# A change to a kernel

A Trainium2 kernel in raw Bass. Each change is traced through the code before it is run; then its result is given, and at the end why.

## The inputs

The reference program's inputs, by name, type and shape:

~~~text
x: float32 [4, 256, 256]
ctx_1024: float32 [4, 256, 128]
pos_1xS: int32 [1, 256]
mask_BxS_ik0: int32 [4, 256]
mask_BxS2_bk0: bool [4, 256]
L0_xattn_W_mem: float32 [256, 128]
L0_xattn_W_gate: float32 [256, 512]
L0_xattn_b_gate: float32 [256]
L0_xattn_norm_w: float32 [256]
L1_xattn_ln_in_w: float32 [256]
L1_xattn_ln_post_attn_w: float32 [256]
L1_xattn_ln_post_cross_w: float32 [256]
L1_xattn_v_qkv: float32 [256, 768]
L1_xattn_l_qkv: float32 [256, 768]
L1_xattn_v_dense: float32 [256, 256]
L1_xattn_l_dense: float32 [256, 256]
L1_xattn_cq_w: float32 [256, 128]
L1_xattn_ckv_w: float32 [128, 256]
L1_xattn_cdense_w: float32 [128, 256]
L1_xattn_v_gate: float32 [256, 688]
L1_xattn_v_up: float32 [256, 688]
L1_xattn_v_down: float32 [688, 256]
L1_xattn_l_gate: float32 [256, 688]
L1_xattn_l_up: float32 [256, 688]
L1_xattn_l_down: float32 [688, 256]
L2_xattn_ln_q_g: float32 [256]
L2_xattn_ln_q_b: float32 [256]
L2_xattn_Wq: float32 [256, 1024]
L2_xattn_Wkv: float32 [128, 2048]
L2_xattn_Wo: float32 [1024, 256]
L2_xattn_attn_gate: float32 [1]
L2_xattn_ln_ff_g: float32 [256]
L2_xattn_ln_ff_b: float32 [256]
L2_xattn_W1: float32 [256, 1024]
L2_xattn_W2: float32 [1024, 256]
L2_xattn_ff_gate: float32 [1]
L3_xattn_W_mem: float32 [256, 128]
L3_xattn_W_gate: float32 [256, 512]
L3_xattn_b_gate: float32 [256]
L3_xattn_norm_w: float32 [256]
~~~

## The kernel

This version passes the check below. Parts that the changes do not touch are left out, as marked.

~~~python
from contextlib import ExitStack
from itertools import chain
import numpy as np
import concourse.bass as bass
from concourse import mybir
F32 = mybir.dt.float32
F32R = mybir.dt.float32r
BF16 = mybir.dt.bfloat16
I32 = mybir.dt.int32
U8 = mybir.dt.uint8
ALU = mybir.AluOpType
ACT = mybir.ActivationFunctionType
AX = mybir.AxisListType
P = 128
BATCH, S, D = 4, 256, 256
# ... lines 16 to 18 left out
DC = D // P
# ... lines 20 to 31 left out
SCALE = [16 ** -0.5, 8 ** -0.5, 64 ** -0.5]
# ... lines 33 to 45 left out
def columns(*sizes):
    at = [0]
    for s in sizes:
        at.append(at[-1] + s)
    return at
GM_MEM, GM_GATE, GM_END = columns(D, 2 * DC * D)
(A_VQKV, A_LQKV, A_VDENSE, A_LDENSE, A_CQ, A_CKV, A_CDENSE, A_END) = columns(
    DC * 3 * D, DC * 3 * D, DC * D, DC * D, DC * P, 2 * P, D)
(M_VGATE, M_LGATE, M_VUP, M_LUP, M_END) = columns(*[DC * I_PAD] * 4)
(M_VDOWN, M_LDOWN, M_DOWN_END) = columns(IC * D, (IC - 1) * D)
(Q_WKV, Q_WQ, Q_END) = columns(2 * INNER, DC * INNER)
Q_EARLY = A_VDENSE
(F_WO, F_W1, F_W2, F_END) = columns(NC2 * D, DC * INNER, NC2 * D)
VECTORS = ["L0_xattn_b_gate", "L0_xattn_norm_w", "L1_xattn_ln_in_w", "L1_xattn_ln_post_cross_w",
           "L1_xattn_ln_post_attn_w", "L2_xattn_ln_q_g", "L2_xattn_ln_q_b", "L2_xattn_ln_ff_g",
           "L2_xattn_ln_ff_b", "L3_xattn_b_gate", "L3_xattn_norm_w"]
# ... lines 62 to 68 stand in the diff
(T_COS, T_SIN, T_FAST, T_END) = columns(ST * P, ST * P, R_END)
KB_END = P
class Signal:
    def __init__(self, sem, per_pass):
        self.sem, self.per_pass = sem, per_pass
    def at(self, it, k):
        return self.sem, it * self.per_pass + k
class Steps:
    def __init__(self, engine, raised):
        self.engine, self.raised, self.n = engine, raised, 0
    def done(self, instruction):
        self.n += 1
        instruction.then_inc(self.raised, 1)
        self.engine.wait_ge(self.raised, self.n)
def weave(order, first, second):
    for turn, steps in enumerate(order):
        for _ in range(steps):
# ... lines 86 to 121 stand in the diff
        def sb(name, cols, dt=F32):
            return stack.enter_context(nc.sbuf_tensor(name, [P, cols], dt))
        def signal(name, per_pass=1):
            return Signal(stack.enter_context(nc.semaphore(name)), per_pass)
        gm_w = sb("gm_w", GM_END)
        attn_w = sb("attn_w", A_END)
        ffn_w = sb("ffn_w", M_END)
        vec = sb("vec", VEC_END)
        const = sb("const", K_END)
        constb = sb("constb", KB_END, BF16)
        fast = sb("fast", R_END, F32R)
# ... lines 133 to 142 stand in the diff
        fold_done = signal("fold_done", 2)
        fold_saved = signal("fold_saved", 2)
        pool_waits = signal("pool_waits")
        vec_step = stack.enter_context(nc.semaphore("vec_step"))
        act_step = stack.enter_context(nc.semaphore("act_step"))
        class Lane:
            def __init__(self, t):
                self.t = t
                def s(name, per_pass=1):
                    return signal(f"{name}_{'AB'[t]}", per_pass)
                def m(name, cols, dt=F32):
                    return sb(f"{name}_{'AB'[t]}", cols, dt)
# ... lines 155 to 199 left out
                self.gm_context = s("gm_context", 2)
                self.gm_context_saved = s("gm_context_saved", 2)
# ... lines 202 to 208 stand in the diff
                self.split_v = s("split_v", 3)
                self.split = s("split", 3)
# ... lines 211 to 258 left out
            def chunk(self, tile, c, lo=0, hi=S):
                return tile[:, c * S + lo:c * S + hi]
            def half(self, bank, h, lo=0, hi=S):
                return self.ps[:, bank, h * S + lo:h * S + hi]
# ... lines 263 to 316 left out
        ones = const[:, K_ONES:K_ONES + P]
# ... lines 318 to 334 left out
        def recip(L, a, g):
# ... lines 336 to 340 left out
        def _(sp):
            for L in lanes:
                sp.sem_inc(L.out_in_dram.sem, 16)
            def memory_weights():
                sp.dma_start(gm_first[:, 0:GM_GATE], gm_d[0][:, 0:GM_GATE]).then_inc(weights_in["gm0_mem"].sem, 16)
# ... lines 346 to 348 left out
            def sequence(L, it):
                n = it * LANES + L.t
                sp.dma_start(L.xin[:], x_d[n:n + 1].rearrange("a p n -> (a p) n")).then_inc(L.inputs_in.sem, 16)
            def context(L, it):
                n = it * LANES + L.t
                sp.dma_start(L.ctx[:], ctx_d[n:n + 1].rearrange("a p n -> (a p) n")).then_inc(L.ctx_in.sem, 16)
            def masks(L, it):
                n = it * LANES + L.t
                sp.dma_start(L.expert_i[:], expert_d[n:n + 1].rearrange("a s -> (a s)").partition_broadcast(P))\
                    .then_inc(L.masks_in.sem, 16)
                sp.dma_start(L.keep_col[:], keep_col_d[n:n + 1].bitcast(U8).rearrange("a (p n) -> (a p) n", p=P))\
                    .then_inc(L.masks_in.sem, 16)
                for r in (0, 64):
                    sp.dma_start(L.keep_row[r:r + 1, :], keep_row_d[n:n + 1].bitcast(U8)).then_inc(L.masks_in.sem, 16)
            context(A, 0)
            memory_weights()
            sequence(A, 0)
# ... lines 366 to 374 stand in the diff
            for it in range(PAIRS):
                if it:
                    sp.wait_ge(*A.pv_done.at(it - 1, 16))
# ... lines 378 to 381 left out
                    for L in lanes:
                        sp.wait_ge(*L.q2_done.at(it - 1, 4))
                sp.dma_start(attn_w[:, 0:A_CQ], l1a_d[:, 0:A_CQ]).then_inc(weights_in["l1a"].sem, 16)
                if it == 0:
                    sp.dma_start(attn_w[:, A_CQ:A_END], l1a_d[:, A_CQ:A_END]).then_inc(weights_in["l1c"].sem, 16)
                if it:
                    sp.wait_ge(*B.pv_done.at(it - 1, 16))
                    sequence(B, it)
                    masks(B, it)
                    sp.wait_ge(*A.gm_scores.at(it - 1, 2))
                    context(A, it)
                    for L in lanes:
                        sp.wait_ge(*L.added_done.at(it - 1, 5))
                else:
                    sp.wait_ge(trig_ready.sem, 1)
                sp.dma_start(ffn_w[:], l1m_d).then_inc(weights_in["l1m"].sem, 16)
                if it:
                    sp.wait_ge(*B.gm_scores.at(it - 1, 2))
                    context(B, it)
                else:
                    sp.dma_start(gm_w[:], gm_d[1]).then_inc(weights_in["gm1"].sem, 16)
                for L in lanes:
                    sp.wait_ge(*L.v_done.at(it, 1))
                sp.dma_start(attn_w[:, 0:Q_WQ], l2q_d[:, Q_WQ:Q_END]).then_inc(weights_in["l2kv"].sem, 16)
                sp.dma_start(attn_w[:, Q_WQ:Q_EARLY], l2q_d[:, 0:Q_EARLY - Q_WQ]).then_inc(weights_in["l2q"].sem, 16)
                for L in lanes:
                    sp.wait_ge(*L.added_done.at(it, 1))
                sp.dma_start(attn_w[:, Q_EARLY:Q_END], l2q_d[:, Q_EARLY - Q_WQ:Q_WQ])\
                    .then_inc(weights_in["l2q"].sem, 16)
                for L in lanes:
                    sp.wait_ge(*L.up_done.at(it, IC))
                sp.dma_start(ffn_w[:, 0:F_END], l2f_d).then_inc(weights_in["l2f"].sem, 16)
            for L in lanes:
                sp.wait_ge(L.out_in_dram.sem, 16 + PAIRS * 16)
        @block.gpsimd
        def _(pool):
# ... lines 418 to 420 left out
            def batch(L, it):
                def add_halves(L, block):
                    a, h0, heads = BLOCKS[block]
                    n0 = a * HEADS + h0
                    for i in range(heads):
# ... lines 426 to 430 left out
                        nc.gpsimd.tensor_tensor(L.key_sums(a, i), p[:, 0:S], p[:, S:2 * S], ALU.add)\
# ... lines 432 to 437 left out
                wait(*L.sq_ready.at(it, 1))
# ... lines 439 to 442 left out
            weave(ORDER["POOL"], *(chain(*(batch(L, it) for it in range(PAIRS))) for L in lanes))
        @block.tensor
# ... lines 445 to 458 stand in the diff
                        pe.wait_ge(L.ctx_in.sem, it * 16 + 16)
                        if it == 0:
                            pe.wait_ge(const_in.sem, 48)
# ... lines 462 to 465 left out
                                                   ident)
                    last.then_inc(L.mem_done.sem, 1)
# ... lines 468 to 473 stand in the diff
                    for c in range(DC):
                        last = nc.tensor.transpose(L.half(1, 0, c * P, (c + 1) * P),
# ... lines 476 to 478 left out
                def fold_weights(L, g):
# ... lines 480 to 483 left out
                    for c in range(DC):
                        last = mm(L.half(1, 1), turned[:, c * P:(c + 1) * P],
                                  w(gm_weights(g), GM_GATE, DC + c, 0, D, D), start=(c == 0), stop=(c == DC - 1))
# ... lines 487 to 524 left out
                def gm_gate_of_x(L, g):
                    x = L.xin if g == 0 else L.x
                    pe.wait_ge(*fold_saved.at(fold(it, g), 2))
                    for c in range(DC):
                        for f in range(DC):
                            mm(L.half(1, c), w(gm_weights(g), GM_GATE, f, c * P, (c + 1) * P, D), L.chunk(x, f),
                               start=(c == 0 and f == 0), stop=False, skip_group_check=True)
                        yield
                def gm_gate_and_context(L, g):
                    pe.wait_ge(*L.gm_context_saved.at(it, g + 1))
                    for c in range(DC):
                        last = mm(L.half(1, c), gm_weights(g)[:, GM_FOLD + c * P:GM_FOLD + (c + 1) * P],
# ... lines 537 to 539 left out
                    for c in range(DC):
                        last = mm(L.half(0, c), gm_weights(g)[:, GM_MEM + c * P:GM_MEM + (c + 1) * P],
# ... lines 542 to 549 stand in the diff
                        .then_inc(L.sumsq_done.sem, 1)
                    yield
                def layer_norm_sum(L, n):
                    pe.wait_ge(*L.added.at(it, 3 + n))
                    pe.wait_ge(*L.v_saved.at(it, 6))
                    for c in range(DC):
                        last = mm(L.half(3, 0), ones, L.chunk(L.x, c), start=(c == 0), stop=(c == DC - 1))
                    last.then_inc(L.sum_done.sem, 1)
                    yield
                def product(out, weights, n, width, lo, L):
                    terms = [(i, a, b) for i in range(4) for a, b in ((0, 0), (0, 1), (1, 0))]
                    for t, (i, a, b) in enumerate(terms):
                        at = (n + i) * width + lo
                        last = mm(out, weights(a)[:, at:at + P], L.x_part(i, b), start=(t == 0),
                                  stop=(t == len(terms) - 1))
                    return last
                def self_qkv(L):
                    pe.wait_ge(weights_in["l1a"].sem, it * 16 + 16)
                    pe.wait_ge(*L.split_v.at(it, 1))
                    parts = [(A_VQKV, L.xv, c) for c in range(DC)] + [(A_LQKV, L.xl, c) for c in range(DC)]
                    for m in range(4):
                        for i, (at, src, c) in enumerate(parts):
                            if m == 0 and i == DC:
                                yield
                                pe.wait_ge(*L.split.at(it, 1))
                            last = mm(L.half(m // 2, m % 2), w(attn_w, at, c, m * P, (m + 1) * P, 3 * D),
                                      L.chunk(src, c), start=(i == 0), stop=(i == 3))
# ... lines 577 to 582 stand in the diff
                                      w(attn_w, at, c, 2 * D, 3 * D, 3 * D), start=(i == 0), stop=(i == 3))
                        if kt == ST - 1:
                            last.then_inc(L.v_done.sem, 1)
                        yield
                def rotate_halves(L):
                    pe.wait_ge(*L.qk_saved.at(it, 2))
                    for m in range(4):
                        last = mm(L.half(m // 2, m % 2), rot, L.chunk(L.big, m), start=True, stop=True)
                    last.then_inc(L.rot_done.sem, 1)
                    yield
                def cross_keys_and_values(L):
# ... lines 594 to 596 left out
                    mm(L.half(0, 0), attn_w[:, A_CKV:A_CKV + P], L.ctx[:], start=True, stop=True)                        .then_inc(L.cross_done.sem, 1)
# ... lines 598 to 619 left out
                def stack_self(L):
                    if it == 0:
                        pe.wait_ge(trig_ready.sem, 1)
# ... lines 623 to 782 left out
                def cross_queries(L):
                    pe.wait_ge(*L.normed.at(it, 3))
# ... lines 785 to 842 left out
                def latent_q(L, half):
                    if half == 0:
                        pe.wait_ge(weights_in["l2q"].sem, it * 32 + 32)
                        pe.wait_ge(*L.normed.at(it, 5))
# ... lines 847 to 894 left out
                def gated_memory(g):
                    yield from gm_queries(L, g)
                    yield from gm_scores(L, g)
                    if g == 0 and L.t == 0:
                        yield from fold_weights(L, 0)
                    yield from gm_gate_of_x(L, g)
                    yield from gm_turn(L, g)
                    yield from gm_read(L, g)
                    yield from gm_gate_and_context(L, g)
# ... lines 904 to 906 left out
                    yield from turn_max(L, block)
                if L.t == 0:
# ... lines 909 to 918 stand in the diff
                yield from maxima(0)
                yield from attend(L, 0)
# ... lines 921 to 923 left out
                yield from sum_squares(L, 2)
# ... lines 925 to 929 left out
                yield from sum_squares(L, 3)
# ... lines 931 to 947 left out
                yield from sum_squares(L, 5)
                yield from ffn_up(L)
                yield from ffn_down(L)
                yield from gated_memory(1)
                yield from sum_squares(L, 6)
            weave(ORDER["PE"], *(chain(*(batch(L, it) for it in range(PAIRS))) for L in lanes))
        @block.scalar
        def _(act):
            fn = nc.scalar.activation
            act.dma_start(vec[:], vec_d).then_inc(const_in.sem, 16)
# ... lines 958 to 969 stand in the diff
            def table(name):
                if loaded[0] != name:
                    nc.scalar.preload_act_table_set(name)
                    loaded[0] = name
            def batch(L, it):
                def memory_save(L, g):
                    act.wait_ge(*L.mem_done.at(it, 2 * g + 1))
                    fn(L.chunk(L.big2, 0), L.half(0, 1), ACT.Copy).then_inc(L.mem_saved.sem, 1)
                    yield
                def gm_queries_save(L, g):
                    act.wait_ge(*L.mem_done.at(it, 2 * g + 2))
                    fn(L.chunk(L.big2, 1), L.half(0, 0), ACT.Copy).then_inc(L.mem_saved.sem, 1)
# ... lines 982 to 987 left out
                def folded_save(L, g):
# ... lines 989 to 991 left out
                    fn(gm_weights(g)[:, GM_FOLD:GM_TURNED], L.half(1, 1), ACT.Copy).then_inc(fold_saved.sem, 1)
                    yield
                def gm_exp(L, g):
                    table("natural_log_exp_and_others")
                    act.wait_ge(*L.gm_max.at(it, g + 1))
                    for qt in range(ST):
                        fn(L.chunk(L.big, qt), L.half(2, qt), ACT.Exp, bias=L.stat[:, 2 + qt:3 + qt],
                           scale=D ** -0.5, accum_out=L.stat[:, 4 + qt:5 + qt]).then_inc(L.gm_exp.sem, 1)
                    yield
                def gm_context_save(L, g):
                    act.wait_ge(*L.gm_context.at(it, g + 1))
                    fn(L.chunk(L.xv, 0), L.half(0, 0), ACT.Copy).then_inc(L.gm_context_saved.sem, 1)
                    yield
                def gm_sigmoid(L, g):
                    bg = VEC[["L0_xattn_b_gate", "L3_xattn_b_gate"][g]]
                    table("sigmoid_and_others")
                    act.wait_ge(*L.gate_done.at(it, 2 * g + 1))
                    for c in range(DC):
                        last = fn(L.chunk(L.xl, c), L.half(1, c), ACT.Sigmoid, bias=vec[:, bg + c:bg + c + 1])
# ... lines 1011 to 1021 stand in the diff
                    fn(L.q[:, 0:512], L.xv[:], ACT.Copy)
                    fn(L.q[:, 512:1024], L.xl[:], ACT.Copy).then_inc(L.x_hi.sem, 1)
                    yield
                def xn_hi(L):
                    act.wait_ge(*L.normed.at(it, 6))
                    fn(L.q[:, 0:512], L.xn[:], ACT.Copy).then_inc(L.x_hi.sem, 1)
                    yield
                def w1_hi(L, u):
                    act.wait_ge(weights_in["l2f"].sem, it * 16 + 16)
                    act.wait_ge(*L.scores_t.at(it, 3 * HEADS))
                    fn(L.unit(IC + u, 0).rearrange("p (n i) -> p n i", i=512), w1_unit(u), ACT.Copy)\
# ... lines 1033 to 1048 left out
                def self_hi(L):
                    act.wait_ge(*L.rotated.at(it, 1))
                    fn(L.parts[:, 0:1024], L.big[:, 1024:2048], ACT.Copy).then_inc(L.hi_ready.sem, 1)
                    yield
                def cross_key_hi(L):
                    act.wait_ge(*L.cross_done.at(it, 1))
                    fn(L.chunk(L.cross_parts, 0), L.half(0, 0), ACT.Copy).then_inc(L.hi_ready.sem, 1)
                    yield
                def cross_query_hi(L):
                    act.wait_ge(*L.cross_done.at(it, 2))
                    fn(L.chunk(L.cross_parts, 2), L.half(0, 0), ACT.Copy).then_inc(L.hi_ready.sem, 1)
                    yield
                def stacked_cross_keys(L):
                    act.wait_ge(*L.k_stacked.at(it, 3))
                    fn(L.cross_keys.rearrange("p (n b s) -> p b n s", n=2, b=2),
                       L.ps[:, 1:3, :].rearrange("p b (n s) -> p b n s", n=2), ACT.Copy).then_inc(L.k_saved.sem, 1)
# ... lines 1065 to 1074 left out
                def stacked_cross_queries(L):
                    act.wait_ge(*L.scores_t.at(it, HEADS))
                    act.wait_ge(*L.q_stacked.at(it, 2))
                    for n in range(2):
                        fn(L.q[:, n * 512:(n + 1) * 512].rearrange("p (b s) -> p b s", b=2),
                           L.ps[:, 2 * n:2 * n + 2, 0:S], ACT.Copy).then_inc(L.q_ready.sem, 1)
# ... lines 1081 to 1103 left out
                def max_save(L, block):
                    act.wait_ge(*L.max_turned.at(it, block + 1))
                    fn(L.max_rows[:], L.half(3, 0), ACT.Copy).then_inc(L.max_saved.sem, 1)
                    yield
                def probabilities(L, block):
                    a, h0, heads = BLOCKS[block]
                    tiles = TILES[a]
                    def exps(i):
# ... lines 1112 to 1116 left out
                        dst = L.weights(a, i)
                        if a == LATENT:
                            for kt in range(ST):
                                last = fn(dst[:, (1 - kt) * S:(2 - kt) * S], L.half(i % SCORE_BANKS[a], 1 - kt), ACT.Exp,
                                          bias=L.key_bias[:, kt:kt + 1], scale=SCALE[a])
# ... lines 1122 to 1125 left out
                    def reciprocals(g):
# ... lines 1127 to 1130 left out
                        fn(r, r, ACT.Exp, scale=-1.0).then_inc(L.recip_ready.sem, 1)
# ... lines 1132 to 1142 left out
                def silu(L):
                    for m in range(IC):
# ... lines 1145 to 1151 left out
                        fn(L.probs[0:rows, (m % 2) * 512:(m % 2) * 512 + S], L.half(m % 4, 0)[0:rows],
                           ACT.Silu).then_inc(L.silu_ready.sem, 1)
                        yield
                def gelu(L):
                    for j in range(4):
                        table("gelu_and_others")
                        act.wait_ge(*L.w1_done.at(it, j + 1))
                        fn(L.big[:, j * 512:(j + 1) * 512], L.ps[:, j, :], ACT.Gelu)\
                            .then_inc(L.gelu_ready.sem, 1)
                        yield
                def gated_memory(g):
                    yield from gm_queries_save(L, g)
# ... lines 1164 to 1169 stand in the diff
                    yield from turned_weights_save(L, 0)
# ... lines 1171 to 1179 stand in the diff
                yield from max_save(L, 0)
                yield from probabilities(L, 0)
                yield from cross_key_hi(L)
                yield from stacked_cross_keys(L)
                yield from rstd(L, 2)
# ... lines 1185 to 1191 left out
                yield from rstd(L, 3)
# ... lines 1193 to 1208 left out
                yield from rstd(L, 5)
                yield from xn_hi(L)
                yield from gelu(L)
                yield from gated_memory(1)
                yield from rstd(L, 6)
                act.wait_ge(*L.normed.at(it, 7))
                n = it * LANES + L.t
                act.dma_start(out_d[n:n + 1].rearrange("a p n -> (a p) n"), L.xn[:]).then_inc(L.out_in_dram.sem, 16)
                yield
            weave(ORDER["ACT"], *(chain(*(batch(L, it) for it in range(PAIRS))) for L in lanes))
        @block.vector
        def _(dve):
            tt = nc.vector.tensor_tensor
# ... lines 1222 to 1228 stand in the diff
                last.then_inc(onehot_ready.sem, 1)
                yield
            dve.wait_ge(const_in.sem, 48)
            def lines(tile, n, cols=S):
                return tile.rearrange("p (n s) -> p n s", s=cols)
# ... lines 1234 to 1239 stand in the diff
                    dve.wait_ge(L.masks_in.sem, it * 64 + 64)
                    step.done(ts(L.sq[:, 0:S], L.expert_i[:], 1.0, None, ALU.is_equal))
                    tt(L.is_v[:, 0:S - 1], L.sq[:, 0:S - 1], L.sq[:, 1:S], ALU.mult)
                    nc.vector.memset(L.is_v[:, S - 1:S], 0.0)
                    ts(L.key_bias[:], L.keep_col[:], 0.0, -BIG * SCALE[LATENT], ALU.is_equal, ALU.mult)
                    dve.wait_ge(*L.rows_cleared.at(it, 1))
                    for r in (0, 64):
                        ins = ts(L.mask_row[r:r + 1, :], L.keep_row[r:r + 1, :], 0.0, -BIG, ALU.is_equal, ALU.mult)
                    ins.then_inc(L.masks_ready.sem, 1)
                    yield
                def gm_max(L, g):
                    dve.wait_ge(*L.gm_scores.at(it, g + 1))
                    step.done(nc.vector.tensor_reduce(L.stat[:, 0:2], L.ps[:, 2, :].rearrange(
                        "p (q k) -> p q k", q=ST), AX.X, ALU.max))
                    ts(L.stat[:, 2:4], L.stat[:, 0:2], -D ** -0.5, None, ALU.mult).then_inc(L.gm_max.sem, 1)
                    yield
                def gm_normalise(L, g):
                    dve.wait_ge(*L.gm_exp.at(it, 2 * g + 2))
                    step.done(nc.vector.reciprocal(L.stat[:, 6:8], L.stat[:, 4:6]))
                    for qt in range(ST):
                        last = ts(L.chunk(L.big, qt), L.chunk(L.big, qt), L.stat[:, 6 + qt:7 + qt], None, ALU.mult)
# ... lines 1261 to 1266 left out
                def gm_fuse(L, g):
                    x = L.xin if g == 0 else L.x
# ... lines 1269 to 1286 stand in the diff
                        for c in range(DC):
                            last = ts(L.chunk(dst, c), L.chunk(dst, c), vec[:, at + c:at + c + 1], None, ALU.add)
                    last.then_inc(L.normed.sem, 1)
# ... lines 1290 to 1296 stand in the diff
                        .then_inc(L.split_v.sem, 1)
                    yield
                    dve.wait_ge(*L.split_v.at(it, n))
                    tt(L.xl[:], src, L.xv[:], ALU.subtract).then_inc(L.split.sem, 1)
                    yield
                def x_lo(L):
                    dve.wait_ge(*L.x_hi.at(it, 1))
                    tt(L.q[:, 1024:1536], L.xv[:], L.q[:, 0:512].bitcast(F32), ALU.subtract)
                    tt(L.q[:, 1536:2048], L.xl[:], L.q[:, 512:1024].bitcast(F32), ALU.subtract)\
# ... lines 1306 to 1312 left out
                def w1_lo(L, u):
                    dve.wait_ge(*L.w_hi.at(it, IC + u + 1))
                    hi, lo = (L.unit(IC + u, part).rearrange("p (n i) -> p n i", i=512) for part in range(2))
                    tt(lo, w1_unit(u), hi.bitcast(F32), ALU.subtract).then_inc(L.w_lo.sem, 1)
                    yield
                def up_lo(L, m):
# ... lines 1319 to 1322 left out
                    tt(lo, up_unit(m), hi.bitcast(F32), ALU.subtract).then_inc(L.w_lo.sem, 1)
# ... lines 1324 to 1332 left out
                def rotate(L):
                    if it == 0:
                        dve.wait_ge(trig_ready.sem, 1)
# ... lines 1336 to 1389 left out
                def maxima(L, block, h):
# ... lines 1391 to 1405 left out
                    step.done(nc.vector.tensor_copy(parts[:, :, 0, :], mx))
                    tt(parts[:, :, 1, :], mx, parts[:, :, 0, :], ALU.subtract).then_inc(L.max_split.sem, 1)
                    yield
                def head_outputs(L, block):
                    a, h0, heads = BLOCKS[block]
                    for g in range(h0 // GROUP[a], (h0 + heads) // GROUP[a]):
                        dve.wait_ge(*L.recip_ready.at(it, GROUP_BASE[a] + g + 1))
                        tt(L.chunk(L.big2, g), L.half(value_bank(a, g), 0), recip(L, a, g), ALU.mult)\
                            .then_inc(L.head_out.sem, 1)
                        yield
                def split_context(L):
                    dve.wait_ge(*L.head_out.at(it, 2))
# ... lines 1418 to 1423 stand in the diff
                        last = tt(x, src, x, ALU.add)
                    else:
                        if n == 3:
                            dve.wait_ge(tanh_ready.sem, 1)
                        last = stt(out=x, in0=src, scalar=tanh_gates[:, n - 3:n - 2], in1=x,
                                   op0=ALU.mult, op1=ALU.add)
# ... lines 1430 to 1450 left out
                def centre(L, n):
                    dve.wait_ge(*L.sum_done.at(it, n + 1))
                    for c in range(DC):
                        last = stt(out=L.chunk(L.xl, c), in0=L.half(3, 0), scalar=-1.0 / D, in1=L.chunk(L.x, c),
                                   op0=ALU.mult, op1=ALU.add)
                    step.done(last)
                    yield from square(L, L.xl)
                def gated_memory(g):
                    yield from gm_max(L, g)
                    yield from gm_normalise(L, g)
                    yield from gm_turned_save(L, g)
                    if g == 0:
                        yield from masks(L)
                    yield from gm_fuse(L, g)
# ... lines 1465 to 1479 stand in the diff
                yield from stacked_self(L)
                yield from all_maxima(0)
# ... lines 1482 to 1485 left out
                yield from add(L, 0)
                yield from square(L, L.x)
                yield from normalise(L, 2, L.x, L.xn, "L1_xattn_ln_post_cross_w")
# ... lines 1489 to 1491 left out
                yield from add(L, 1)
# ... lines 1493 to 1517 left out
def tables():
# ... lines 1519 to 1524 left out
    const = np.zeros((P, K_END), f)
    const[:, K_IDENT:K_IDENT + P] = np.eye(P)
    const[:, K_ONES:K_ONES + P] = 1.0
    for r in range(P):
        j = r % dim
        const[r + dim // 2 if j < dim // 2 else r - dim // 2, K_ROT + r] = -1.0 if j < dim // 2 else 1.0
    trig = np.zeros((P, T_END), f)
    for at, table in ((T_COS, np.cos(emb)), (T_SIN, np.sin(emb))):
        spread = table[:, rows % dim]
        for c in range(ST):
            trig[:, at + c * P:at + (c + 1) * P] = spread[c * P:(c + 1) * P]
    const[:, K_IOTA] = rows
    const[:, K_SUM16 + 16:K_SUM16 + 32] = 1.0
# ... lines 1538 to 1543 stand in the diff
    for a, dims in ((SELF, 16), (CROSS, 8)):
        d = rows % 32
        for what, blocks in enumerate(PLACED):
            for n, one in enumerate(blocks):
                if one == "1":
                    fast[rows, R_PLACE + (4 * a + what) * P + d // dims * (P // SHARE[a]) + n * dims + d % dims] = 1.0
    half = rows % 64
    fast[rows, R_EYE + 64 + half] = 1.0
    for part in range(2):
        fast[:, R_CAUSAL + part * P:R_CAUSAL + (part + 1) * P] = np.where(
# ... lines 1554 to 1560 left out
    fast[[0, 64], R_ONE] = 1.0
    return const, (b.view(np.uint32) >> 16).astype(np.uint16), trig
def kernel(**inputs):
# ... lines 1564 to 1575 left out
        at = (IC - 1) * P + 64
# ... lines 1577 to 1582 left out
    const, constb, trig = tables()
# ... lines 1584 to 1616 left out
~~~

## The check

Each version is built for the chip and then run in the instruction-level simulator with its race detector on. The run must end, and the outputs must be finite and agree with the reference within bounds. A version can fail by a data race, a semaphore race, a deadlock, NaN or inf, wrong values, a read of memory that it has not written, or a refusal by the build. The simulator fills memory that was never written with NaN and refuses most reads of bytes that still belong to an earlier tile.

## Change 1, to the kernel above

~~~diff
--- before.py
+++ after.py
@@ -62,7 +62,7 @@
 VEC = {n: DC * i for i, n in enumerate(VECTORS)}
 VEC_GATES = DC * len(VECTORS)
 VEC_END = VEC_GATES + 2
-(K_IDENT, K_ONES, K_ROT, K_IOTA, K_EPS, K_SUM16, K_SUM8, K_END) = columns(P, P, P, 1, 2, 48, 56)
+(K_IDENT, K_ONES, K_ROT, K_IOTA, K_EPS, K_SUM16, K_SUM8, K_END) = columns(P, P, P, 1, 3, 48, 56)
 Q_HI, Q_LO, K_HI, K_LO = range(4)
 PLACED = ["1010", "0100", "1100", "0010"]
 (R_PLACE, R_EYE, R_CAUSAL, R_SEL64, R_SEL32, R_ONE, R_END) = columns(8 * P, 192, 2 * P, HEADS, HEADS, 1)
@@ -86,36 +86,7 @@
             next((first, second)[turn % 2], None)
     for _ in chain(first, second):
         pass
-ORDER = {
-    "PE": [
-        0, 1, 2, 1, 1, 1, 4, 3, 1, 1, 1, 2, 2, 1, 2, 1, 1, 1, 1, 7, 5, 1, 2, 3, 1, 2, 1, 2, 2, 2, 1, 1, 1,
-        1, 2, 1, 2, 3, 1, 1, 1, 2, 1, 3, 2, 1, 1, 1, 2, 1, 1, 4, 3, 1, 2, 1, 3, 1, 2, 4, 1, 3, 1, 1, 1, 1,
-        2, 1, 1, 1, 1, 1, 2, 2, 2, 3, 1, 1, 1, 2, 2, 1, 2, 1, 2, 1, 4, 8, 1, 4, 1, 4, 1, 8, 1, 4, 1, 1, 2,
-        2, 3, 1, 1, 1, 6, 1, 3, 2, 7, 2, 4, 1, 1, 1, 3, 2, 1, 2, 1, 2, 2, 1, 1, 1, 1, 3, 2, 2, 2, 2, 4, 1,
-        3, 1, 2, 2, 2, 2, 2, 2, 1, 1, 1, 2, 2, 1, 2, 1, 2, 2, 1, 1, 4, 1, 3, 1, 2, 5, 8, 1, 1, 1, 3, 3, 1,
-        1, 1, 1, 2, 2, 3, 2, 1, 1, 2, 1, 2, 2, 1, 1, 3, 3, 1, 1, 1, 1, 8, 5, 1, 2, 1, 1, 4, 1, 4, 1, 1, 1,
-        1, 2, 1, 2, 3, 2, 3, 1, 3, 1, 2, 1, 1, 1, 4, 2, 1, 2, 1, 2, 1, 3, 2, 2, 2, 5, 2, 1, 2, 1, 1, 1, 1,
-        2, 1, 1, 1, 1, 2, 2, 1, 1, 2, 1, 1, 1, 2, 2, 1, 2, 1, 2, 1, 5, 4, 1, 3, 1, 3, 1, 14, 2, 4, 5, 1, 9,
-        1, 1, 1, 2, 1, 4, 1, 1, 1, 4, 2, 1, 1, 2, 1, 3, 2, 2, 2, 2, 4, 1, 3, 1, 2, 2, 1, 2, 1, 2, 2, 3, 1,
-        2, 1, 2, 1, 1, 1, 1, 2, 1, 2, 1, 1, 2, 3, 2, 1, 2, 2, 1, 1, 4, 1, 2, 4, 1, 3, 5, 1, 1, 1, 2, 2, 1,
-        1, 3, 2, 1, 1, 3, 1, 1],
-    "ACT": [
-        0, 1, 2, 1, 1, 1, 2, 1, 1, 1, 1, 1, 2, 1, 1, 2, 1, 1, 1, 4, 5, 8, 1, 3, 2, 3, 2, 4, 2, 1, 2, 1, 5,
-        1, 4, 1, 2, 1, 1, 2, 4, 13, 1, 2, 2, 2, 4, 4, 4, 1, 4, 1, 2, 8, 4, 2, 2, 4, 3, 2, 3, 1, 2, 1, 2, 1,
-        4, 3, 3, 3, 1, 3, 1, 8, 12, 1, 3, 2, 2, 9, 1, 3, 11, 1, 3, 3, 2, 1, 2, 2, 6, 1, 1, 1, 1, 1, 1, 1, 1,
-        1, 3, 2, 1, 1, 2, 1, 2, 2, 1, 1, 1, 1, 3, 2, 4, 5, 18, 1, 2, 4, 1, 2, 1, 4, 1, 3, 2, 9, 1, 2, 14, 1,
-        2, 4, 4, 6, 1, 3, 1, 3, 4, 3, 2, 1, 3, 1, 1, 2, 1, 1, 3, 8, 5, 9, 12, 1, 3, 2, 2, 12, 1, 2, 8, 1, 3,
-        2, 3, 9, 1, 3, 3, 1, 3, 6, 2, 2, 2, 2, 1, 1, 1, 1],
-    "DVE": [
-        0, 1, 1, 1, 1, 1, 2, 2, 2, 2, 2, 1, 1, 1, 1, 1, 1, 6, 3, 2, 1, 4, 2, 4, 2, 4, 2, 4, 1, 1, 14, 6, 1,
-        3, 4, 1, 2, 4, 1, 6, 1, 4, 1, 3, 17, 17, 4, 2, 5, 2, 3, 2, 5, 2, 2, 5, 1, 5, 4, 1, 1, 1, 4, 1, 3, 2,
-        2, 1, 1, 7, 1, 4, 11, 1, 4, 1, 1, 2, 2, 2, 1, 1, 1, 3, 7, 1, 1, 1, 1, 1, 1, 1, 1, 1, 1, 1, 1, 1, 1,
-        1, 2, 2, 1, 1, 2, 2, 3, 3, 6, 2, 2, 1, 4, 1, 4, 1, 4, 1, 4, 1, 1, 15, 1, 3, 9, 1, 4, 4, 1, 1, 3, 2,
-        4, 1, 5, 18, 13, 1, 1, 3, 4, 2, 1, 3, 1, 6, 1, 4, 3, 1, 5, 1, 3, 2, 3, 8, 1, 4, 8, 1, 2, 1, 2, 1, 4,
-        13, 1, 1, 3, 2, 2, 1, 1, 1, 3, 6, 2, 1, 2, 3, 1, 1, 1, 1],
-    "POOL": [
-        0, 1, 1, 1, 1, 14, 2, 2, 14, 8, 8, 9, 10, 1, 16, 16, 8, 8, 8, 8],
-}
+ORDER = {"PE": [], "ACT": [], "DVE": [], "POOL": []}
 def build(nc, x_d, ctx_d, pos_d, expert_d, keep_row_d, keep_col_d, gm_d, l1a_d, l1m_d, l1d_d, l2q_d, l2f_d,
           vec_d, const_d, constb_d, trig_d, out_d):
     with ExitStack() as stack:
@@ -133,10 +104,12 @@
         cos = sb("cos", S)
         sin = sb("sin", S)
         tanh_gates = sb("tanh_gates", 2)
+        norm_pair = sb("norm_pair", 2 * DC)
         weights_in = {n: signal(f"weights_in_{n}") for n in ("gm0", "gm1", "gm0_mem", "l1a", "l1c", "l1m", "l2kv", "l2q", "l2f")}
         const_in = signal("const_in")
         onehot_ready = signal("onehot_ready")
         trig_in = signal("trig_in")
+        pos_in = signal("pos_in")
         trig_done = signal("trig_done")
         trig_ready = signal("trig_ready")
         tanh_ready = signal("tanh_ready")
@@ -202,7 +175,7 @@
                 self.gate_done = s("gate_done", 4)
                 self.gate_saved = s("gate_saved", 2)
                 self.sum_done = s("sum_done", 2)
-                self.sq_ready = s("sq_ready", 7)
+                self.sq_ready = s("sq_ready", 6)
                 self.sumsq_done = s("sumsq_done", 7)
                 self.rstd_ready = s("rstd_ready", 7)
                 self.normed = s("normed", 7)
@@ -366,9 +339,9 @@
             sp.dma_start(const[:], const_d).then_inc(const_in.sem, 16)
             context(B, 0)
             sequence(B, 0)
+            sp.dma_start(ffn_w[:, T_END:T_END + S].bitcast(I32), pos_d.rearrange("a s -> (a s)").partition_broadcast(P))\
+                .then_inc(pos_in.sem, 16)
             gate_weights()
-            sp.dma_start(ffn_w[:, T_END:T_END + S].bitcast(I32), pos_d.rearrange("a s -> (a s)").partition_broadcast(P))\
-                .then_inc(trig_in.sem, 16)
             sp.dma_start(ffn_w[:, 0:T_END], trig_d).then_inc(trig_in.sem, 16)
             for L in lanes:
                 masks(L, 0)
@@ -445,14 +418,14 @@
         def _(pe):
             mm = nc.tensor.matmul
             def rotary_tables(L):
-                pe.wait_ge(trig_in.sem, 32)
+                pe.wait_ge(trig_in.sem, 16)
                 pe.wait_ge(onehot_ready.sem, 1)
                 for half, table in enumerate((T_COS, T_SIN)):
                     for c in range(ST):
-                        last = mm(L.half(0, half), ffn_w[:, table + c * P:table + (c + 1) * P],
+                        last = mm(L.half(3, half), ffn_w[:, table + c * P:table + (c + 1) * P],
                                   onehot[:, c * S:(c + 1) * S], start=(c == 0), stop=(c == ST - 1))
-                last.then_inc(trig_done.sem, 1)
-                yield
+                    last.then_inc(trig_done.sem, 1)
+                    yield
             def batch(L, it):
                 def turn_memory(L, g):
                     if g == 0:
@@ -468,6 +441,7 @@
                     yield
                 def turn_weights(L, g):
                     if g == 0:
+                        pe.wait_ge(const_in.sem, 48)
                         pe.wait_ge(weights_in["gm0_mem"].sem, it * 16 + 16)
                     else:
                         pe.wait_ge(weights_in["gm1"].sem, 16)
@@ -542,8 +516,16 @@
                                   L.chunk(L.xv, 0), start=True, stop=True)
                     last.then_inc(L.gate_done.sem, 1)
                     yield
+                def sum_squares_of_both(L):
+                    pe.wait_ge(*L.sq_ready.at(it, 1))
+                    for half in range(2):
+                        for c in range(DC):
+                            by = ones if half else norm_pair[:, c:c + 1].to_broadcast([P, P])
+                            last = mm(L.half(2, half), by, L.chunk(L.sq, c), start=(c == 0), stop=(c == DC - 1))
+                        last.then_inc(L.sumsq_done.sem, 1)
+                        yield
                 def sum_squares(L, n):
-                    pe.wait_ge(*L.sq_ready.at(it, n + 1))
+                    pe.wait_ge(*L.sq_ready.at(it, n))
                     if n == 2:
                         pe.wait_ge(*L.k_saved.at(it, 5))
                     mm(L.half(2, 0), ones, L.chunk(L.sq, 0), start=True, stop=True)\
@@ -577,6 +559,8 @@
                         if m % 2:
                             last.then_inc(L.qk_done.sem, 1)
                         yield
+                    if it == 0 and L.t == 0:
+                        pe.wait_ge(trig_ready.sem, 1)
                     for kt in range(ST):
                         for i, (at, src, c) in enumerate(parts):
                             last = mm(L.half(3, kt), L.chunk(src, c, kt * P, (kt + 1) * P),
@@ -909,10 +893,9 @@
                     yield from turn_weights(L, 0)
                 yield from turn_memory(L, 0)
                 yield from gated_memory(0)
-                yield from sum_squares(L, 0)
                 if it == 0 and L.t == 0:
                     yield from rotary_tables(L)
-                yield from sum_squares(L, 1)
+                yield from sum_squares_of_both(L)
                 yield from self_qkv(L)
                 yield from rotate_halves(L)
                 yield from stack_self(L)
@@ -958,12 +941,14 @@
             act.dma_start(constb[:], constb_d.bitcast(BF16)).then_inc(const_in.sem, 16)
             act.wait_ge(const_in.sem, 48)
             fn(tanh_gates[:], vec[:, VEC_GATES:VEC_GATES + 2], ACT.Tanh).then_inc(tanh_ready.sem, 1)
+            def fast_tables():
+                act.wait_ge(trig_in.sem, 16)
+                fn(fast[:], ffn_w[:, T_FAST:T_END], ACT.Copy)
+                yield
             def rotary_tables(L):
-                act.wait_ge(trig_in.sem, 32)
-                fn(fast[:], ffn_w[:, T_FAST:T_END], ACT.Copy)
-                act.wait_ge(trig_done.sem, 1)
-                fn(cos[:], L.half(0, 0), ACT.Copy)
-                fn(sin[:], L.half(0, 1), ACT.Copy).then_inc(trig_ready.sem, 1)
+                act.wait_ge(trig_done.sem, 2)
+                fn(cos[:], L.half(3, 0), ACT.Copy)
+                fn(sin[:], L.half(3, 1), ACT.Copy).then_inc(trig_ready.sem, 1)
                 yield
             step = Steps(act, act_step)
             loaded = [""]
@@ -1011,11 +996,13 @@
                     last.then_inc(L.gate_saved.sem, 1)
                     yield
                 def rstd(L, n):
-                    eps = const[:, K_EPS + (n in (4, 5)):K_EPS + (n in (4, 5)) + 1]
+                    at = K_EPS + (2, 0, 0, 0, 1, 1, 0)[n]
+                    eps = const[:, at:at + 1]
+                    scale = L.recip if n == 1 else L.rstd
                     table("natural_log_exp_and_others")
                     act.wait_ge(*L.sumsq_done.at(it, n + 1))
-                    step.done(fn(L.rstd[:], L.half(2, 0), ACT.Ln, bias=eps, scale=1.0 / D))
-                    fn(L.rstd[:], L.rstd[:], ACT.Exp, scale=-0.5).then_inc(L.rstd_ready.sem, 1)
+                    step.done(fn(scale[:], L.half(2, int(n == 1)), ACT.Ln, bias=eps, scale=1.0 / D))
+                    fn(scale[:], scale[:], ACT.Exp, scale=-0.5).then_inc(L.rstd_ready.sem, 1)
                     yield
                 def x_hi(L):
                     act.wait_ge(*L.split.at(it, 3))
@@ -1164,6 +1151,8 @@
                     if g == 0 and L.t == 0:
                         yield from folded_save(L, 0)
                     yield from gm_exp(L, g)
+                    if it == 0 and g == 0 and L.t == 0:
+                        yield from fast_tables()
                     yield from gm_context_save(L, g)
                     yield from gm_sigmoid(L, g)
                 if L.t == 0:
@@ -1171,9 +1160,9 @@
                 yield from memory_save(L, 0)
                 yield from gated_memory(0)
                 yield from rstd(L, 0)
+                yield from rstd(L, 1)
                 if it == 0 and L.t == 0:
                     yield from rotary_tables(L)
-                yield from rstd(L, 1)
                 yield from qk_save(L)
                 yield from self_hi(L)
                 yield from stacked_self(L)
@@ -1222,7 +1211,7 @@
             ts = nc.vector.tensor_scalar
             stt = nc.vector.scalar_tensor_tensor
             def rotary_onehot():
-                dve.wait_ge(trig_in.sem, 32)
+                dve.wait_ge(pos_in.sem, 16)
                 for c in range(ST):
                     last = ts(onehot[:, c * S:(c + 1) * S], pos_i, const[:, K_IOTA:K_IOTA + 1], float(c * P),
                               ALU.subtract, ALU.is_equal)
@@ -1234,6 +1223,10 @@
             def spread(row, n):
                 return row.unsqueeze(1).to_broadcast([P, n, S])
             step = Steps(dve, vec_step)
+            fused_w, self_w = (vec[:, VEC[n]:VEC[n] + DC] for n in ("L0_xattn_norm_w", "L1_xattn_ln_in_w"))
+            tt(norm_pair[:, DC:2 * DC], fused_w, self_w, ALU.mult)
+            step.done(tt(norm_pair[:, 0:DC], fused_w, fused_w, ALU.mult))
+            ts(norm_pair[:, 0:DC], norm_pair[:, 0:DC], 1e-6, None, ALU.add)
             def batch(L, it):
                 def masks(L):
                     dve.wait_ge(L.inputs_in.sem, it * 16 + 16)
@@ -1269,18 +1262,24 @@
                     dve.wait_ge(*L.gate_saved.at(it, g + 1))
                     dve.wait_ge(*L.gate_done.at(it, 2 * g + 2))
                     step.done(tt(L.xl[:], L.xl[:], L.ps[:, 0, :], ALU.mult))
-                    step.done(tt(L.xl[:], L.xl[:], x[:], ALU.add))
-                    yield from square(L, L.xl)
+                    if g:
+                        step.done(tt(L.xl[:], L.xl[:], x[:], ALU.add))
+                        yield from square(L, L.xl)
+                    else:
+                        step.done(tt(L.x[:], L.xl[:], x[:], ALU.add))
+                        tt(L.sq[:], L.x[:], L.x[:], ALU.mult).then_inc(L.sq_ready.sem, 1)
+                        yield
                 def square(L, src):
                     step.done(tt(L.sq[:], src[:], src[:], ALU.mult))
                     tt(L.chunk(L.sq, 0), L.chunk(L.sq, 0), L.chunk(L.sq, 1), ALU.add).then_inc(L.sq_ready.sem, 1)
                     yield
                 def normalise(L, n, src, dst, weight, bias=None):
-                    at = VEC[weight]
+                    by = norm_pair[:, DC:2 * DC] if n == 0 else vec[:, VEC[weight]:VEC[weight] + DC]
+                    scale = L.recip if n == 1 else L.rstd
                     dve.wait_ge(*L.rstd_ready.at(it, n + 1))
                     for c in range(DC):
-                        last = stt(out=L.chunk(dst, c), in0=L.chunk(src, c), scalar=vec[:, at + c:at + c + 1],
-                                   in1=L.rstd[:], op0=ALU.mult, op1=ALU.mult)
+                        last = stt(out=L.chunk(dst, c), in0=L.chunk(src, c), scalar=by[:, c:c + 1],
+                                   in1=scale[:], op0=ALU.mult, op1=ALU.mult)
                     if bias:
                         step.done(last)
                         at = VEC[bias]
@@ -1290,7 +1289,7 @@
                     yield
                 def split(L, n, src):
                     if n != 2:
-                        dve.wait_ge(*L.normed.at(it, 2 if n == 1 else 4))
+                        dve.wait_ge(*L.normed.at(it, 1 if n == 1 else 4))
                     if n == 1:
                         dve.wait_ge(*L.masks_ready.at(it, 1))
                     tt(lines(L.xv[:], DC), lines(src, DC), spread(L.is_v[:], DC), ALU.mult)\
@@ -1418,6 +1417,8 @@
                     yield from split(L, 2, L.big2[:, 0:512])
                 def add(L, n):
                     dve.wait_ge(*L.added_done.at(it, n + 1))
+                    if n == 0:
+                        dve.wait_ge(*L.normed.at(it, 2))
                     src = L.ps[:, 2:4, 0:S] if n == 2 else L.ps[:, 0, :].rearrange("p (c s) -> p c s", s=S)
                     x = L.x[:].rearrange("p (c s) -> p c s", s=S)
                     if n < 3:
@@ -1465,15 +1466,13 @@
                 def all_maxima(block):
                     for h in range(BLOCKS[block][2]):
                         yield from maxima(L, block, h)
-                yield from gated_memory(0)
                 if L.t == 0 and it == 0:
                     yield from rotary_onehot()
-                yield from normalise(L, 0, L.xl, L.x, "L0_xattn_norm_w")
-                dve.wait_ge(*L.normed.at(it, 1))
-                yield from square(L, L.x)
+                yield from gated_memory(0)
                 dve.wait_ge(L.out_in_dram.sem, it * 16 + 16)
-                yield from normalise(L, 1, L.x, L.xn, "L1_xattn_ln_in_w")
+                yield from normalise(L, 0, L.x, L.xn, None)
                 yield from split(L, 1, L.xn[:])
+                yield from normalise(L, 1, L.x, L.x, "L0_xattn_norm_w")
                 yield from self_values(L)
                 yield from rotate(L)
                 yield from self_lo(L)
@@ -1538,6 +1537,7 @@
     const[:, K_SUM8 + 24:K_SUM8 + 32] = 1.0
     const[:, K_EPS] = 1e-6
     const[:, K_EPS + 1] = 1e-5
+    const[:, K_EPS + 2] = 1e-12
     b = np.zeros((P, KB_END), f)
     b[:, 0:P] = np.eye(P)
     fast = trig[:, T_FAST:T_END]
~~~

### Trace

1. The hunks in order.
- `K_EPS` grows from 2 to 3 columns.
- `ORDER` becomes four empty lists.
- New tile `norm_pair` (2*DC = 4 columns), new signal `pos_in`; `sq_ready` goes from 7 to 6 per pass.
- SP: the position DMA moves before `gate_weights()` and raises `pos_in`; only the table DMA raises `trig_in`.
- PE: rotary tables go to bank 3, `trig_done` counts 2, a `const_in` wait in `turn_weights`, new `sum_squares_of_both` in bank 2, `sum_squares` index shifted, a `trig_ready` wait before the V products, a changed call order.
- ACT: `fast_tables` split off, `rotary_tables` reads bank 3, `rstd` picks eps, half and `L.recip`.
- DVE: one-hot waits `pos_in` and moves earlier, `norm_pair` is written, and `gm_fuse`, `normalise`, `split`, `add` and the call order change.
- Table: `const[:, K_EPS + 2] = 1e-12`.

2. Eps columns. `K_EPS` now has columns for 1e-6, 1e-5 and 1e-12. `(2, 0, 0, 0, 1, 1, 0)[n]` gives 1e-5 for n = 4, 5 as before, 1e-12 for n = 0, and 1e-6 otherwise. `K_SUM16` and `K_SUM8` shift by name through `columns`.

3. Is the merged normalisation right? Let y be the fused value and w, w1 the two weights. The first norm gives h = y·w·r with r² = 1/(mean y² + 1e-6). The second needs y·w·w1·r / sqrt(r²·mean(w²y²) + 1e-6), which equals y·w·w1 / sqrt(mean((w² + 1e-6)y²) + 1e-12). `norm_pair[:, 0:DC]` holds w² + 1e-6 and `norm_pair[:, DC:2 * DC]` holds w·w1. Half 0 contracts with the first, eps 1e-12; half 1 with `ones`, eps 1e-6. `normalise(L, 0, L.x, L.xn, None)` writes the second norm's result; `normalise(L, 1, L.x, L.x, "L0_xattn_norm_w")` writes h. The algebra holds.

4. Is `norm_pair` written before PE reads it? DVE writes it after `dve.wait_ge(const_in.sem, 48)`, and the add of 1e-6 follows a `step.done`. Lane A's first `sq_ready` increment is a later DVE instruction, after several further waited steps. PE waits `pe.wait_ge(*L.sq_ready.at(it, 1))`. The Trainium skill's VectorE queue is strict FIFO, so the producer precedes that increment.

5. `sq_ready` counts. Producers per pass: one in `gm_fuse` for g = 0, then one for each of n = 2 to 6, which is six. `sum_squares(L, 2)` waits for 2 and `sum_squares(L, 6)` for 6; `sum_squares_of_both` waits for 1. POOL's `wait(*L.sq_ready.at(it, 1))` still meets the fuse event; what POOL does after it is left out.

6. `normed`: n = 0 raises it to 1, n = 1 to 2. `split` for n = 1 reads `xn` and waits for 1. `add` for n = 0 waits for 2, which covers the in-place write of `L.x`. Both agree.

7. `L.recip` as a [P, S] scale: its declaration is left out. ACT writes it in `rstd(L, 1)`, DVE reads it in `normalise` 1, and ACT later rewrites it in `reciprocals`. ACT passes `act.wait_ge(*L.rotated.at(it, 1))` in between, and `rotate` follows `normalise` 1 on DVE. That reuse is ordered.

8. Rotary tables. DVE waits `pos_in` 16 and PE waits `trig_in` 16 and `onehot_ready`. ACT waits `trig_done` 2 before reading both halves of bank 3, and PE waits `trig_ready` before V overwrites bank 3. Storage of `onehot` is left out. `fast` is copied on ACT before the trig copies that raise `trig_ready`.

9. Bank 2 in `sum_squares_of_both`: `last.then_inc(L.sumsq_done.sem, 1)` sits inside the `half` loop. After half 0 the semaphore is 1 and ACT's `rstd(L, 0)` may read `L.half(2, 0)`. PE goes straight on to write `L.half(2, 1)`, the same 2 KiB bank (each half is 256 fp32, 1 KiB) and the same quadrants. No wait lies between them. The Trainium skill's PSUM page says a TensorE write and a ScalarE read of one bank and quadrant collide even at disjoint columns. This is a real overlap hazard; whether the detector judges by bank or by bytes is not on the printed lines.

10. Empty `ORDER`. In `weave(order, first, second)` the `enumerate(order)` loop makes no trip. What remains is `for _ in chain(first, second): pass`, which exhausts all of lane A's generator, every pass included, before lane B's first item. This holds for PE, ACT, DVE and POOL. Question: does anything lane A needs depend on lane B progressing?

11. SP in it = 0. It loads `l1a`, `l1c`, waits `trig_ready` (lane A supplies it), loads `l1m`, `gm1`, then runs `for L in lanes: sp.wait_ge(*L.v_done.at(it, 1))`. A.v_done reaches 1 in A's `self_qkv`. B.v_done reaches 1 only in B's `self_qkv`, on the PE queue. Only after both does SP issue the `l2kv` DMA and then the two `l2q` DMAs.

12. PE in the same pass. Later in lane A's stream stands `latent_q`, whose `pe.wait_ge(weights_in["l2q"].sem, it * 32 + 32)` needs 32. Those increments come from the SP DMAs behind the B.v_done wait. B's `self_qkv` stands behind all of A's PE instructions. PE waits for SP, and SP waits for an instruction later in PE's own stream. Each engine has a single program counter, so PE cannot pass the wait.

13. Does any other line break that cycle? The printed SP stream is the only loader of `l2q`, and `v_done` is printed with one increment, at `kt == ST - 1` in `self_qkv`. The old order lists alternated lanes from the first entries, so B reached V before A's latent layer needed its weights. With the lists empty nothing does. The cycle stands on every schedule.

14. Remaining places. `norm_pair[:, c:c + 1].to_broadcast([P, P])` as stationary operand keeps dim 0 on partitions and uses step 0 along the free dim; the Trainium skill states no bar to that. The `const_in` wait in `turn_weights` is met by three preamble DMAs. Neither changes the finding.

15. Weighing. The bank 2 overlap of step 9 comes earlier in time but its report depends on the detector's granularity and on timing. The cycle of steps 11 to 13 is certain: A's `latent_q` needs `l2q`, SP holds `l2q` behind B.v_done, and B's V products sit behind A on PE. The forecast is a hang, with the bank conflict as the nearest rival.

Verdict before the run: it deadlocks (chance of passing: 3 in 100).

### Result

The version failed with a data race.

~~~text
PsumBankConflict: PSUM bank conflict (core 0): Activation READ(ps_A) and the earlier PE WRITE(ps_A) both use PSUM bank 2, partitions 0-31, and nothing orders them: the earlier instruction is PE instruction #32 and engine Activation is only synchronized with PE instructions through #30.
Prior Instruction I-626 :  PE Matmult out=[dt.float32@ps_A_set+1280:[[2048, 128], [1, 256]]] in=[dt.float32@probs_A_set+256:[[1024, 128], [1, 256]], dt.float32@const_set+128:[[492, 128], [1, 128]]] start_tensor_calc=False stop_tensor_calc=True tile_size=(128, 128) tile_position=(0, 0)  update:S[sumsq_done_A]++1
Current Instruction I-5542 : ACT Activation wait:S[sumsq_done_A]>=1 out=[dt.float32@rstd_A_set:[[256, 128], [1, 256]]] in=[dt.float32@ps_A_set+1024:[[2048, 128], [1, 256]], dt.float32@const_set+387:[[492, 128], [1, 1]], 0.00390625, 0] func=ActivationFunctionType.Ln  update:S[act_step]++1
~~~

## Trying a fix

Step 9 found this: ps_A+1280 is half 1 of bank 2, whose closing matmul is PE #32, and ps_A+1024 is half 0, which `rstd(L, 0)` reads on `sumsq_done_A` >= 1, covering PE only through #30. Steps 10 to 13 add a second fault, from the empty `ORDER`.

~~~diff
--- before.py
+++ after.py
@@ -87,5 +87,34 @@
     for _ in chain(first, second):
         pass
-ORDER = {"PE": [], "ACT": [], "DVE": [], "POOL": []}
+ORDER = {
+    "PE": [
+        0, 1, 2, 1, 1, 1, 4, 3, 1, 1, 1, 2, 2, 1, 2, 1, 1, 1, 1, 7, 5, 1, 2, 3, 1, 2, 1, 2, 2, 2, 1, 1, 1,
+        1, 2, 1, 2, 3, 1, 1, 1, 2, 1, 3, 2, 1, 1, 1, 2, 1, 1, 4, 3, 1, 2, 1, 3, 1, 2, 4, 1, 3, 1, 1, 1, 1,
+        2, 1, 1, 1, 1, 1, 2, 2, 2, 3, 1, 1, 1, 2, 2, 1, 2, 1, 2, 1, 4, 8, 1, 4, 1, 4, 1, 8, 1, 4, 1, 1, 2,
+        2, 3, 1, 1, 1, 6, 1, 3, 2, 7, 2, 4, 1, 1, 1, 3, 2, 1, 2, 1, 2, 2, 1, 1, 1, 1, 3, 2, 2, 2, 2, 4, 1,
+        3, 1, 2, 2, 2, 2, 2, 2, 1, 1, 1, 2, 2, 1, 2, 1, 2, 2, 1, 1, 4, 1, 3, 1, 2, 5, 8, 1, 1, 1, 3, 3, 1,
+        1, 1, 1, 2, 2, 3, 2, 1, 1, 2, 1, 2, 2, 1, 1, 3, 3, 1, 1, 1, 1, 8, 5, 1, 2, 1, 1, 4, 1, 4, 1, 1, 1,
+        1, 2, 1, 2, 3, 2, 3, 1, 3, 1, 2, 1, 1, 1, 4, 2, 1, 2, 1, 2, 1, 3, 2, 2, 2, 5, 2, 1, 2, 1, 1, 1, 1,
+        2, 1, 1, 1, 1, 2, 2, 1, 1, 2, 1, 1, 1, 2, 2, 1, 2, 1, 2, 1, 5, 4, 1, 3, 1, 3, 1, 14, 2, 4, 5, 1, 9,
+        1, 1, 1, 2, 1, 4, 1, 1, 1, 4, 2, 1, 1, 2, 1, 3, 2, 2, 2, 2, 4, 1, 3, 1, 2, 2, 1, 2, 1, 2, 2, 3, 1,
+        2, 1, 2, 1, 1, 1, 1, 2, 1, 2, 1, 1, 2, 3, 2, 1, 2, 2, 1, 1, 4, 1, 2, 4, 1, 3, 5, 1, 1, 1, 2, 2, 1,
+        1, 3, 2, 1, 1, 3, 1, 1],
+    "ACT": [
+        0, 1, 2, 1, 1, 1, 2, 1, 1, 1, 1, 1, 2, 1, 1, 2, 1, 1, 1, 4, 5, 8, 1, 3, 2, 3, 2, 4, 2, 1, 2, 1, 5,
+        1, 4, 1, 2, 1, 1, 2, 4, 13, 1, 2, 2, 2, 4, 4, 4, 1, 4, 1, 2, 8, 4, 2, 2, 4, 3, 2, 3, 1, 2, 1, 2, 1,
+        4, 3, 3, 3, 1, 3, 1, 8, 12, 1, 3, 2, 2, 9, 1, 3, 11, 1, 3, 3, 2, 1, 2, 2, 6, 1, 1, 1, 1, 1, 1, 1, 1,
+        1, 3, 2, 1, 1, 2, 1, 2, 2, 1, 1, 1, 1, 3, 2, 4, 5, 18, 1, 2, 4, 1, 2, 1, 4, 1, 3, 2, 9, 1, 2, 14, 1,
+        2, 4, 4, 6, 1, 3, 1, 3, 4, 3, 2, 1, 3, 1, 1, 2, 1, 1, 3, 8, 5, 9, 12, 1, 3, 2, 2, 12, 1, 2, 8, 1, 3,
+        2, 3, 9, 1, 3, 3, 1, 3, 6, 2, 2, 2, 2, 1, 1, 1, 1],
+    "DVE": [
+        0, 1, 1, 1, 1, 1, 2, 2, 2, 2, 2, 1, 1, 1, 1, 1, 1, 6, 3, 2, 1, 4, 2, 4, 2, 4, 2, 4, 1, 1, 14, 6, 1,
+        3, 4, 1, 2, 4, 1, 6, 1, 4, 1, 3, 17, 17, 4, 2, 5, 2, 3, 2, 5, 2, 2, 5, 1, 5, 4, 1, 1, 1, 4, 1, 3, 2,
+        2, 1, 1, 7, 1, 4, 11, 1, 4, 1, 1, 2, 2, 2, 1, 1, 1, 3, 7, 1, 1, 1, 1, 1, 1, 1, 1, 1, 1, 1, 1, 1, 1,
+        1, 2, 2, 1, 1, 2, 2, 3, 3, 6, 2, 2, 1, 4, 1, 4, 1, 4, 1, 4, 1, 1, 15, 1, 3, 9, 1, 4, 4, 1, 1, 3, 2,
+        4, 1, 5, 18, 13, 1, 1, 3, 4, 2, 1, 3, 1, 6, 1, 4, 3, 1, 5, 1, 3, 2, 3, 8, 1, 4, 8, 1, 2, 1, 2, 1, 4,
+        13, 1, 1, 3, 2, 2, 1, 1, 1, 3, 6, 2, 1, 2, 3, 1, 1, 1, 1],
+    "POOL": [
+        0, 1, 1, 1, 1, 14, 2, 2, 14, 8, 8, 9, 10, 1, 16, 16, 8, 8, 8, 8],
+}
 def build(nc, x_d, ctx_d, pos_d, expert_d, keep_row_d, keep_col_d, gm_d, l1a_d, l1m_d, l1d_d, l2q_d, l2f_d,
           vec_d, const_d, constb_d, trig_d, out_d):
@@ -426,5 +455,4 @@
                                   onehot[:, c * S:(c + 1) * S], start=(c == 0), stop=(c == ST - 1))
                     last.then_inc(trig_done.sem, 1)
-                    yield
             def batch(L, it):
                 def turn_memory(L, g):
@@ -524,4 +552,5 @@
                             last = mm(L.half(2, half), by, L.chunk(L.sq, c), start=(c == 0), stop=(c == DC - 1))
                         last.then_inc(L.sumsq_done.sem, 1)
+                    for _ in range(3 if it == 0 and L.t == 0 else 2):
                         yield
                 def sum_squares(L, n):
@@ -895,5 +924,5 @@
                 yield from gated_memory(0)
                 if it == 0 and L.t == 0:
-                    yield from rotary_tables(L)
+                    rotary_tables(L)
                 yield from sum_squares_of_both(L)
                 yield from self_qkv(L)
@@ -945,5 +974,4 @@
                 act.wait_ge(trig_in.sem, 16)
                 fn(fast[:], ffn_w[:, T_FAST:T_END], ACT.Copy)
-                yield
             def rotary_tables(L):
                 act.wait_ge(trig_done.sem, 2)
@@ -1001,5 +1029,5 @@
                     scale = L.recip if n == 1 else L.rstd
                     table("natural_log_exp_and_others")
-                    act.wait_ge(*L.sumsq_done.at(it, n + 1))
+                    act.wait_ge(*L.sumsq_done.at(it, max(n, 1) + 1))
                     step.done(fn(scale[:], L.half(2, int(n == 1)), ACT.Ln, bias=eps, scale=1.0 / D))
                     fn(scale[:], scale[:], ACT.Exp, scale=-0.5).then_inc(L.rstd_ready.sem, 1)
@@ -1153,5 +1181,5 @@
                     yield from gm_exp(L, g)
                     if it == 0 and g == 0 and L.t == 0:
-                        yield from fast_tables()
+                        fast_tables()
                     yield from gm_context_save(L, g)
                     yield from gm_sigmoid(L, g)
@@ -1217,5 +1245,4 @@
                               ALU.subtract, ALU.is_equal)
                 last.then_inc(onehot_ready.sem, 1)
-                yield
             dve.wait_ge(const_in.sem, 48)
             def lines(tile, n, cols=S):
@@ -1468,10 +1495,13 @@
                         yield from maxima(L, block, h)
                 if L.t == 0 and it == 0:
-                    yield from rotary_onehot()
+                    rotary_onehot()
                 yield from gated_memory(0)
+                if L.t == 0 and it == 0:
+                    yield
                 dve.wait_ge(L.out_in_dram.sem, it * 16 + 16)
                 yield from normalise(L, 0, L.x, L.xn, None)
                 yield from split(L, 1, L.xn[:])
                 yield from normalise(L, 1, L.x, L.x, "L0_xattn_norm_w")
+                yield
                 yield from self_values(L)
                 yield from rotate(L)
~~~

`rstd(L, 0)` now waits for 2, so both matmul groups of bank 2 end before its read, and the total stays 7. The restored lists let B reach `v_done` before A needs `l2q`. Moved and added yields keep each lane's step count as those lists were made for. The risk is an alignment that rests on left-out lines, or a hidden race over storage such as `onehot`; passing is somewhat likelier than not. Chance of passing: 67 in 100.

The patched version passed the check.

The run confirms that the patched version passes; it was not run on a chip. Waiting for 2 cures the conflict and gives up the overlap of `rstd(L, 0)` with half 1's matmuls. The restored lists take back the empty `ORDER`, a part of the change. No run tested them alone, nor the moved and added yields, so neither the hang nor the need for those yields is proven.

## Why change 1 failed

The deciding rule is printed in the message and stated by the PSUM page that step 9 cites: two engines must be ordered per bank and quadrant, even at disjoint columns.

The original kernel used bank 2 for both sums too, but its second sum waited on an `sq_ready` that followed the first `rstd`.

A run on a chip could go wrong when the accesses overlap: the page reports a `PSUM_COLLISION` error and wrong read data.

The trace in hindsight. Step 9 found the faulting pair but left it open with "whether the detector judges by bank or by bytes is not on the printed lines". The PSUM page it cited gives bank and quadrant for the chip, and the message shows that the detector judges by bank too.

Step 15 then ranked the hang above it and made the report of the overlap depend on the detector's granularity and on timing. The message rests on missing order: "nothing orders them". That absence is fixed in the code. The conflict sits in lane A's first pass before `self_qkv`, far ahead of `latent_q`, so it is met first.

The printed waits support the cycle of steps 10 to 13. No run shows it, because the simulator stopped at the conflict. The patched version does not have the empty lists; it restores the interleaving ones and passed.

To carry over. When two results with separate semaphore increments are placed in halves of one PSUM bank, on the same quadrants, and another engine reads the first, check that this reader waits for the writer of the second, or that the writer of the second waits for this reader, as in the original kernel. A missing order that is met early outranks a certain hang that is met later.
